# A change to a kernel

A Trainium2 kernel in Tile for eight cores. Each change is traced through the code before it is run; then its result is given, and at the end why.

## The inputs

From the reference program:

~~~python
kernel_name = 'mk_conv_seq_d1_conv_nchw256_07e6e9'
_drawn_inputs = setup_float32
def setup_float32(seed: int = 0):
    np.random.seed(seed)
    _w = jnp.asarray
    def _rec_inputs():
        import jax
        import jax.numpy as jnp
        _gk = jax.random.key(0)
        x = -0.0002422 + 1 * jax.random.normal(jax.random.fold_in(_gk, 1), (64, 256, 64, 25), jnp.float32)
        return x
    x = _rec_inputs()
    def _L0_conv_setup():
        import jax, jax.numpy as jnp
        import numpy as np
        PSP_SIZES = (1, 4, 8, 16)
        def conv1x1(x, w, b):
            return jnp.einsum('bctv,oc->botv', x, w) + b[None, :, None, None]
        def psp(feats):
            n, c, t, v = feats.shape
            f = feats.reshape(n * v, c, t)
            outs = []
            for s in PSP_SIZES:
                p = f.reshape(n * v, c, s, t // s).mean(axis=-1)
                outs.append(p.reshape(n, c, s * v))
            return jnp.concatenate(outs, axis=-1)
        key = jax.random.key(0)
        ks = jax.random.split(key, 8)
        B, C, T, V = (64, 256, 64, 25)
        C2 = C // 2
        std = 0.02
        return {'x': jax.random.normal(ks[0], (B, C, T, V), dtype=jnp.float32), 'g_w': jax.random.normal(ks[1], (C2, C), dtype=jnp.float32) * std, 'g_b': jnp.zeros((C2,), dtype=jnp.float32), 'theta_w': jax.random.normal(ks[2], (C2, C), dtype=jnp.float32) * std, 'theta_b': jnp.zeros((C2,), dtype=jnp.float32), 'W_w': jax.random.normal(ks[3], (C, C2), dtype=jnp.float32) * std, 'W_b': jnp.zeros((C,), dtype=jnp.float32), 'bn_gamma': jnp.ones((C,), dtype=jnp.float32), 'bn_beta': jnp.zeros((C,), dtype=jnp.float32), 'bn_mean': jnp.zeros((C,), dtype=jnp.float32), 'bn_var': jnp.ones((C,), dtype=jnp.float32)}
    _L0_conv_all = _L0_conv_setup()
    _L0_conv_in = {k: v for k, v in _L0_conv_all.items() if k in ('g_w', 'g_b', 'theta_w', 'theta_b', 'W_w', 'W_b', 'bn_gamma', 'bn_beta', 'bn_mean', 'bn_var', )}
    del _L0_conv_all
    return {
        "x": x,
        "L0_conv_g_w": _L0_conv_in["g_w"],
        "L0_conv_g_b": _L0_conv_in["g_b"],
        "L0_conv_theta_w": _L0_conv_in["theta_w"],
        "L0_conv_theta_b": _L0_conv_in["theta_b"],
        "L0_conv_W_w": _L0_conv_in["W_w"],
        "L0_conv_W_b": _L0_conv_in["W_b"],
        "L0_conv_bn_gamma": _L0_conv_in["bn_gamma"],
        "L0_conv_bn_beta": _L0_conv_in["bn_beta"],
        "L0_conv_bn_mean": _L0_conv_in["bn_mean"],
        "L0_conv_bn_var": _L0_conv_in["bn_var"],
    }
def setup_float32(seed=0):
    import zlib
    import numpy as np
    out = dict(_drawn_inputs(seed))
    spreads = {'L0_conv_g_b': (0.0, 0.8),
     'L0_conv_theta_b': (0.0, 0.1),
     'L0_conv_W_b': (0.0, 0.1),
     'L0_conv_bn_gamma': (1.0, 0.2),
     'L0_conv_bn_beta': (0.0, 0.1),
     'L0_conv_bn_mean': (0.0, 0.1),
     'L0_conv_bn_var': (1.0, 0.2)}
    factors = {'L0_conv_g_w': 8.0, 'L0_conv_theta_w': 8.0, 'L0_conv_W_w': 8.0}
    for name, (base, spread) in spreads.items():
        noise = np.random.default_rng([zlib.crc32(name.encode()), seed]).standard_normal(out[name].shape)
        drawn = base * np.exp(spread * noise) if base else spread * noise
        out[name] = jnp.asarray(drawn.astype(out[name].dtype))
    for name, factor in factors.items():
        out[name] = (out[name] * factor).astype(out[name].dtype)
    return out
def setup_inputs():
    return {k: jnp.asarray(v).astype(jnp.bfloat16) for k, v in setup_float32(0).items()}
~~~

## The kernel

This version passes the check below.

~~~python
import concourse.tile as tile
from concourse import mybir, bass, masks
from concourse.libnrt import CoreAddress, get_dma_mask_from_physical, logical_to_physical_core_id
BF = mybir.dt.bfloat16
F32 = mybir.dt.float32
ET = mybir.EngineType
ACTF = mybir.ActivationFunctionType
ALU = mybir.AluOpType
AX = mybir.AxisListType
P = 128
NB = 8
N = 1600
H = 800
Q = 400
NS = 2
ST = 6
def build(NB, R, off, flex=True):
    ops = {}
    def op(key, engs, deps, pr, acq=None, rel=None, t0=0.0):
        ops[key] = dict(key=key, engs=engs, deps=deps, pr=pr, acq=acq, rel=rel, t0=t0)
    A, D, G, E = "A", "D", "G", "P"
    MM = 0.205
    for b in range(NB):
        B = b * R - (off['s0'] if b == 0 else 0) - (off['s1'] if b == 1 else 0)
        x0 = [4.4, 5.4] if b == 0 else [7.0 + 2.45 * b] * 2
        for h in range(2):
            op(("th", b, h), {E: 4 * MM}, [("tw",)] if b == 0 else ([("f", b - 1, 11 if b == 1 else off["gth"])] + ([("f", b - 2, 11)] if b > 1 else [])), B + off["th"] + h, acq=("th", b, h), t0=x0[h])
            op(("the", b, h), {A: .81, D: .96} if flex else {A: .81}, [("th", b, h)], B + off["th"] + h + .5, rel=("th", b, h), t0=(6.5 if b == 0 else 0))
        if b == 0:
            for h in range(2):
                op(("g", b, h), {E: 4 * MM}, [("gw",)], B + off["pp"] + h, acq=("g", b, h), t0=x0[h])
                op(("s4", b, h), {D: .9}, [("g", b, h)], B + off["pp"] + h + .5, rel=("g", b, h))
            op(("ph4", b), {A: .52}, [("s4", b, 0), ("s4", b, 1)], B + off["pp"] + 2, t0=6.5)
        else:
            for k in range(2):
                for i in range(3):
                    op(("x4", b, k, i), {G: 1.0 if i == 2 else 1.16}, ([("x4", b, k, i - 1)] if i else ([("x4", b, 0, 2)] if k else ([("f", b - 1, off["gx"]), ("x4", b - 1, 1, 2)] if b > 1 else [("ph4", 0)]))) + ([("pp", b - 1)] if b > 1 and i == 2 else []), B + off["x4"] + k + .3 * i, t0=x0[1])
            op(("pp", b), {E: 2 * MM}, [("x4", b, 1, 2), ("x4", b, 0, 2)], B + off["pp"], acq=("pp", b))
            op(("ph4", b), {A: .48, D: .5} if flex else {A: .48}, [("pp", b)] + [("f", b - 2, 11), ("pg", b - 2)] if b > 1 else [("pp", b)], B + off["pp"] + .5, rel=("pp", b))
        psd = [.56, .67, .39, .42, .27, .20, .25]
        for i in range(7):
            op(("ps", b, i), {G: psd[i]}, [("ph4", b)] if i == 0 else [("ps", b, {1: 0, 2: 0, 3: 2, 4: 2, 5: 4, 6: 5}[i])] + ([("f", b - 2, 11), ("pg", b - 2)] if b > 1 else []) + ([("ps", b - 1, 6)] if b and i == 0 else []), B + off["ps"] + .3 * i)
        op(("pg", b), {E: .45}, [("ps", b, i) for i in range(7)], B + off["pg"], acq=("pg", b))
        op(("gt", b), {D: .47}, [("pg", b)] + ([("gs", b - 2, 1, 0), ("gs", b - 2, 1, 1)] if b > 1 else []), B + off["pg"] + .5, rel=("pg", b))
        for u in range(12):
            t, h = divmod(u, 2)
            dp = [("the", b, h), ("ph4", b)] + ([("ps", b, 1)] if t >= 3 else []) + ([("ps", b, 3), ("ps", b, 6)] if t >= 4 else [])
            if u: dp.append(("f", b, u - 1))
            op(("f", b, u), {E: 2 * MM}, dp, B + off["f"] + u * off["fs"], acq=("f", b, u))
            op(("m", b, u), {D: .9}, [("f", b, u)], B + off["f"] + u * off["fs"] + .1)
            op(("x", b, u), {A: .905}, [("m", b, u)] + ([("y", b - 2, h, t)] if b > 1 else []), B + off["f"] + u * off["fs"] + .2, rel=("f", b, u))
        for gi, (t0, t1) in enumerate(((0, 4), (4, 6))):
            o = B + off["st%d" % gi]
            n = (b, gi)
            us = range(2 * t0, 2 * t1)
            fast = b in (0, NB - 1) and gi == 1
            C = D if fast else G
            op(("mt",) + n, {D: .15}, [("m", b, u) for u in us] + ([("gs", b - 2, gi, 0), ("gs", b - 2, gi, 1)] if b > 1 else []), o)
            op(("d",) + n, {C: .2}, [("mt",) + n], o)
            op(("w",) + n, {A: .1}, [("d",) + n], o)
            op(("q",) + n, {C: .2}, [("w",) + n] + [("x", b, u) for u in us], o)
            op(("zt",) + n, {C: .2}, [("q",) + n], o)
            op(("rz",) + n, {D: .11}, [("zt",) + n], o)
            op(("rr",) + n, {C: .2}, [("rz",) + n], o)
            for h in range(2):
                op(("gs", b, gi, h), {D: .34} if fast and h == 0 else {G: .99 if gi == 0 else .57}, [("rr",) + n, ("gt", b)] + ([("y", b - 1, h, t1 - 1)] if b else []), o + .1 * h)
        for h in range(2):
            for t in range(6):
                op(("y", b, h, t), {E: 2 * MM}, [("gs", b, 0 if t < 4 else 1, h), ("x", b, 2 * t + h)] + ([("y", b, h, t - 1)] if t else []), B + off["y"] + h + .1 * t, acq=("y", b, h) if t == 0 else None)
            op(("ym", b, h), {D: .9}, [("y", b, h, 5)], B + off["y"] + 1 + h)
            op(("yx", b, h), {A: .905}, [("ym", b, h)] + ([("z", b - 1, h, 0), ("z", b - 1, h, 1)] if b else []), B + off["y"] + 1.1 + h, rel=("y", b, h))
        o = B + off["z"]
        op(("yt", b), {D: .15}, [("ym", b, 0), ("ym", b, 1)], o)
        op(("yw", b), {A: .1}, [("yt", b)], o)
        op(("yq", b), {D: .2}, [("yw", b), ("yx", b, 0), ("yx", b, 1)], o)
        op(("yr", b), {D: .32}, [("yq", b)], o)
        for h in range(2):
            op(("wr", b, h), {D: .2}, [("yr", b)] + ([("ct",)] if b == 0 else [("z", b - 1, h, 0), ("z", b - 1, h, 1)]), o + .1)
            for k in range(2):
                if b in (0, NB - 1):
                    op(("zd", b, h, k), {E: 2 * MM}, [("ct",)] + [("y", b, hh, 5) for hh in range(2)], o + .2 + h + .1 * k, acq=("z", b, h, k))
                    op(("z", b, h, k), {E: 2 * MM}, [("zd", b, h, k), ("wr", b, h), ("yx", b, h)], o + .2 + h + .1 * k)
                else:
                    op(("z", b, h, k), {E: 4 * MM}, [("wr", b, h), ("yx", b, h)], o + .2 + h + .1 * k, acq=("z", b, h, k))
                op(("ze", b, h, k), {A: .81, D: .96}, [("z", b, h, k)], o + .3 + h + .1 * k, rel=("z", b, h, k))
        op(("send", b), {G: .7}, [("ze", b, h, k) for h in range(2) for k in range(2)], o + 2)
        if b + 2 < NB:
            op(("cred", b), {G: .5}, [("send", b + 1)], B + off["f"] + 100, t0=0)
            ops[("cred", b)]["delay"] = off["cred"]
    op(("tw",), {D: .2}, [], -100, t0=4.2)
    op(("gw",), {D: .2}, [], -100, t0=5.1)
    op(("c1",), {G: 3.5}, [], 8, t0=9)
    op(("ctp",), {E: .42}, [("c1",)], 9, acq=("ct",))
    op(("ct",), {D: .2}, [("ctp",)], 9, rel=("ct",))
    return ops
def plan(ops, nslots=4, reserve=1, fmax=3, win=.15, thr=2):
    LAT = {("P", "D"): .2, ("P", "A"): .2, ("P", "G"): .2}
    succ = {k: [] for k in ops}
    nd = {}
    ready = {}
    for k, o in ops.items():
        o["deps"] = list(dict.fromkeys(o["deps"]))
        nd[k] = len(o["deps"])
        for d in o["deps"]:
            succ[d].append(k)
        ready[k] = {e: o["t0"] for e in o["engs"]}
    avail = {k: None for k in ops if nd[k] == 0}
    free = {e: 0.0 for e in "PADG"}
    slots = {i: 0.0 for i in range(nslots)}
    held = {}
    out = []
    while avail:
        best = None
        nfreeF = sum(1 for k in held if k[0] == "f")
        cand = []
        for k in avail:
            o = ops[k]
            for e in o["engs"]:
                st = max(free[e], ready[k][e])
                if o["acq"]:
                    if not slots: continue
                    if k[0] == "f" and (nfreeF >= fmax or len(slots) < reserve + 1): continue
                    st = max(st, min(slots.values()))
                cand.append((st, o["pr"], k, e))
        st0 = min(c[0] for c in cand)
        st, pr, k, e = min(((max(c[0], st0), c[1], c[2], c[3], c[0]) for c in cand if c[0] <= st0 + 1e-9), key=lambda c: c[1])[:4]
        o = ops[k]
        alts = [c for c in cand if c[3] == e and c[1] < pr - thr and c[0] < st + win and not (ops[c[2]]["acq"])]
        if alts:
            st, pr, k, e = min(alts, key=lambda c: c[1]); o = ops[k]
        en = st + o["engs"][e]
        free[e] = en
        sl = None
        if o["acq"]:
            sl = min(slots, key=lambda i: slots[i])
            del slots[sl]
            held[o["acq"]] = sl
        if o["rel"]:
            s = held.pop(o["rel"])
            slots[s] = en + .06
        del avail[k]
        out.append((st, en, e, k, sl))
        for d in succ[k]:
            nd[d] -= 1
            for e2 in ready[d]:
                l = LAT.get((e, e2), .12) if e2 != e else (0.0 if e == "P" else .1 if e in "G" else 0.06)
                ready[d][e2] = max(ready[d][e2], en + l + ops[d].get("delay", 0))
            if nd[d] == 0:
                avail[d] = None
    assert len(out) == len(ops), len(out)
    out.sort(key=lambda r: r[0])
    return out
OFF = {'th': -9.4, 'x4': -10.33, 'pp': -7.69, 'ps': 1.73, 'pg': -4.16, 'f': -3.61, 'fs': 1.27, 'st0': 5.77, 'st1': 6.62, 'y': 18.44, 'z': 19.26, 'cred': 9, 's0': 0.19, 's1': -0.85, 'gth': 7, 'gx': 2, 'win': 0.15, 'thr': 0, 'R': 16.56, 'rs': 0, 'fm': 2}
def sched():
    ops = build(NB, OFF["R"], OFF)
    order = plan(ops, 4, OFF["rs"], OFF["fm"], OFF["win"], OFF["thr"])
    took, held = {}, []
    for t0, t1, e, key, sl in order:
        if ops[key]["acq"]:
            took[ops[key]["acq"]] = sl, t0
        if ops[key]["rel"]:
            held.append(took.pop(ops[key]["rel"]) + (t1 + 0.1,))
    return order, held
def input_shard_spec():
    return {"x": (("core_a", "core_b", "hbm"), None, None, None)}
def _peer(arm, rank):
    lg = arm.logical - arm.logical % 8 + rank
    ph = logical_to_physical_core_id(lg, arm.node_id_4)
    return ph, CoreAddress.from_physical(ph)
def kernel(tc, ins, outs):
    nc = tc.nc
    out = outs[0]
    pre = "L0_conv_"
    xv = ins["x"][:].rearrange("b (k p) t v -> b p k (t v)", p=P)
    ov = out[:].rearrange("b (k p) t v -> b p k (t v)", p=P)
    import contextlib
    with contextlib.ExitStack() as es:
        pool = lambda name, bufs: es.enter_context(tc.sbuf_pool(name=name, bufs=bufs))
        cst = pool("cst", 1)
        rp = pool("recvp", 1)
        wk = pool("wk", 1)
        psp = es.enter_context(tc.psum_pool(name="psp", bufs=1))
        recv = [rp.tile([P, 7, 2, N], BF, name=f"recv{i}") for i in range(NS)]
        xt = [rp.tile([P, 2, N], BF, name=f"x{b}") for b in range(NB)]
        ps = [psp.tile([P, 2, 512], F32, name=f"ps{i}") for i in range(4)]
        two = lambda shape, dt, n: [wk.tile(shape, dt, name=f"{n}{i}") for i in range(2)]
        es.enter_context(tc.manual_schedule())
        for h in range(2):
            nc.sync.dma_start(out=xt[0][:, :, h * H:(h + 1) * H], in_=xv[0][:, :, h * H:(h + 1) * H])
        gw = cst.tile([P, 256], BF, name="gw")
        tw = cst.tile([P, 256], BF, name="tw")
        ww = cst.tile([P, 2, P], BF, name="ww")
        vec = cst.tile([P, 12], BF, name="vec")
        vf = cst.tile([P, 12], F32, name="vf")
        nc.scalar.dma_start(out=tw[:], in_=ins[pre + "theta_w"][:])
        nc.scalar.dma_start(out=gw[:], in_=ins[pre + "g_w"][:])
        cols = {}
        c = 0
        for nm in ("theta_b", "g_b"):
            nc.gpsimd.dma_start(out=vf[:, c:c + 1], in_=ins[pre + nm][:].rearrange("(p o) -> p o", o=1))
            cols[nm] = c
            c += 1
        ident = cst.tile([P, P], BF, name="ident")
        masks.make_identity(nc, ident[:])
        nc.sync.dma_start(out=ww[:], in_=ins[pre + "W_w"][:].rearrange("(k p) c -> p k c", p=P))
        for nm in ("W_b", "bn_gamma", "bn_beta", "bn_mean", "bn_var"):
            nc.sync.dma_start(out=vec[:, c:c + 2], in_=ins[pre + nm][:].rearrange("(k p) -> p k", p=P),
                              allow_slow_non_contiguous=True)
            cols[nm] = c
            c += 2
        for b in range(1, NB):
            nc.sync.dma_start(out=xt[b][:], in_=xv[b])
        V = lambda nm, n=2: vf[:, cols[nm]:cols[nm] + n]
        tb = V("theta_b", 1)
        gb = V("g_b", 1)
        gwT = cst.tile([P, 2, P], BF, name="gwT")
        twT = cst.tile([P, 2, P], BF, name="twT")
        wT = cst.tile([P, 256], BF, name="wT")
        wsc = cst.tile([P, 2, P], BF, name="wsc")
        diag = cst.tile([P, 2, P], BF, name="diag")
        ve = cst.tile([P, 2], F32, name="ve")
        half = cst.tile([P, 2], F32, name="half")
        inv = cst.tile([P, 2], F32, name="inv")
        scl = cst.tile([P, 2], F32, name="scl")
        zb = cst.tile([P, 2], F32, name="zb")
        warm = cst.tile([P, 1], F32, name="warm")
        wz = cst.tile([P, 128], BF, name="wz")
        nc.vector.memset(wz[:], 0.0)
        nc.vector.memset(half[:], -0.5)
        nc.scalar.activation(warm[:], half[:, 0:1], ACTF.Exp)
        phis = two([P, ST * P], BF, "phi")
        for t in phis:
            nc.vector.memset(t[:, 725:], 0.0)
        def spin(n, i):
            for _ in range(n):
                nc.tensor.matmul(ps[i][:, 1, 400:512], wz[:, :P], wz[:, :112], start=True, stop=True)
        for _ in range(32):
            nc.tensor.matmul(ps[3][:, 0, :P], wz[:, :P], wz[:], start=True, stop=True)
        f32v = lambda i: ps[i][:, :, :Q]
        bfv = lambda i, t: ps[i][:, 0].bitcast(BF)[:, :t * P].rearrange("p (t q) -> p t q", t=t)
        v2 = lambda ap: ap.rearrange("p (j q) -> p j q", j=2)
        act = nc.scalar
        dve = nc.vector
        gp = nc.gpsimd
        mm = nc.tensor.matmul
        th = two([P, 2, H], BF, "th")
        gT = two([P, ST, P], BF, "gT")
        E = two([P, ST, 2, H], BF, "E")
        x4 = wk.tile([P, 2, Q], BF, name="x4")
        ta = wk.tile([P, Q], F32, name="ta")
        tb2 = wk.tile([P, Q], F32, name="tb2")
        s8 = wk.tile([P, 200], F32, name="s8")
        s16 = wk.tile([P, 100], F32, name="s16")
        s32 = wk.tile([P, 50], F32, name="s32")
        s64 = wk.tile([P, 25], F32, name="s64")
        gs = wk.tile([P, 2, ST, P], BF, name="gs")
        Ey = wk.tile([P, 2, H], BF, name="Ey")
        wr = wk.tile([P, 2, 256], BF, name="wr")
        nm = wk.tile([P, NB, ST, 2], F32, name="nm")
        zs = wk.tile([P, NB, ST, 2], F32, name="zs")
        nmy = wk.tile([P, NB, 2], F32, name="nmy")
        zy = wk.tile([P, NB, 2], F32, name="zy")
        st = {n: two([P, ST] + ([2] if n in "dwqr" else []), F32, "st" + n) for n in "mdwqzur"}
        sy = {n: two([P, 2 if n in "wqr" else 1], F32, "sy" + n) for n in "mwqzur"}
        slot = {}
        def run(key, e, sl, cc):
            k0, b, a = key[0], key[1] if len(key) > 1 else None, key[2:]
            eng = {"A": act, "D": dve, "G": gp}.get(e)
            if k0 in ("tw", "gw"):
                src, dst = (tw, twT) if k0 == "tw" else (gw, gwT)
                i = 0 if k0 == "tw" else 1
                pt = bfv(i, 2)
                for k in range(2):
                    nc.tensor.transpose(pt[:, k], src[:, k * P:(k + 1) * P], ident[:])
                dve.tensor_copy(dst[:], pt)
            elif k0 == "c1":
                gp.tensor_copy(vf[:, 2:], vec[:, 2:])
                gp.tensor_scalar(ve[:], V("bn_var"), 1e-5, None, ALU.add)
                gp.tensor_tensor(inv[:], ve[:], half[:], ALU.pow)
                gp.tensor_tensor(scl[:], inv[:], V("bn_gamma"), ALU.mult)
                gp.tensor_tensor(zb[:], V("W_b"), V("bn_mean"), ALU.subtract)
                gp.tensor_tensor(zb[:], zb[:], scl[:], ALU.mult)
                gp.tensor_tensor(zb[:], zb[:], V("bn_beta"), ALU.add)
                for k in range(2):
                    sb = scl[:, k:k + 1].to_broadcast([P, P])
                    gp.tensor_tensor(wsc[:, k], ww[:, k], sb, ALU.mult)
                    gp.tensor_tensor(diag[:, k], ident[:], sb, ALU.mult)
            elif k0 == "ctp":
                slot[("ct",)] = sl
                for k in range(2):
                    nc.tensor.transpose(bfv(sl, 2)[:, k], wsc[:, k], ident[:])
            elif k0 == "ct":
                dve.tensor_copy(v2(wT[:]), bfv(slot[key], 2))
            elif k0 in ("th", "g"):
                h, = a
                slot[key] = sl
                w = twT if k0 == "th" else gwT
                for k in range(2):
                    for j in range(2):
                        mm(ps[sl][:, j, :Q], w[:, k], xt[b][:, k, h * H + j * Q:h * H + (j + 1) * Q],
                           start=(k == 0), stop=(k == 1))
            elif k0 == "the":
                src, dst = f32v(slot[("th", b) + a]), v2(th[b % 2][:, a[0]])
                if e == "A":
                    act.activation(dst, src, ACTF.Identity, bias=tb)
                else:
                    dve.tensor_scalar(dst, src, tb, None, ALU.add)
            elif k0 == "s4":
                h, = a
                dve.tensor_reduce(v2(ta[:, h * 200:(h + 1) * 200]),
                                  f32v(slot[("g", b, h)]).rearrange("p j (q f) -> p j q f", f=4), AX.X, ALU.add)
            elif k0 == "x4":
                k, i = a
                xr = xt[b][:, k].rearrange("p (q f) -> p q f", f=4)
                if i == 0:
                    gp.tensor_tensor(ta[:], xr[:, :, 0], xr[:, :, 1], ALU.add)
                elif i == 1:
                    gp.tensor_tensor(tb2[:], xr[:, :, 2], xr[:, :, 3], ALU.add)
                else:
                    gp.tensor_tensor(x4[:, k], ta[:], tb2[:], ALU.add)
            elif k0 == "pp":
                slot[key] = sl
                for k in range(2):
                    mm(ps[sl][:, 0, :Q], gwT[:, k], x4[:, k], start=(k == 0), stop=(k == 1))
            elif k0 == "ph4":
                src = ta[:] if b == 0 else ps[slot[("pp", b)]][:, 0, :Q]
                dst = phis[b % 2][:, 0:400]
                if e == "A":
                    act.activation(dst, src, ACTF.Identity, bias=gb, scale=0.25)
                else:
                    dve.tensor_scalar(dst, src, 0.25, gb, ALU.mult, ALU.add)
            elif k0 == "ps":
                phi = phis[b % 2]
                r = lambda ap: ap.rearrange("p (q f) -> p q f", f=2)
                add = lambda o, i: gp.tensor_tensor(o, r(i)[:, :, 0], r(i)[:, :, 1], ALU.add)
                i, = a
                if i == 0:
                    add(s8[:], phi[:, 0:400])
                elif i == 1:
                    gp.tensor_scalar(phi[:, 400:600], s8[:], 0.5, None, ALU.mult)
                elif i == 2:
                    add(s16[:], s8[:])
                elif i == 3:
                    gp.tensor_scalar(phi[:, 600:700], s16[:], 0.25, None, ALU.mult)
                elif i == 4:
                    add(s32[:], s16[:])
                elif i == 5:
                    add(s64[:], s32[:])
                else:
                    gp.tensor_scalar(phi[:, 700:725], s64[:], 1.0 / 16, None, ALU.mult)
            elif k0 == "pg":
                slot[key] = sl
                for t in range(ST):
                    nc.tensor.transpose(bfv(sl, ST)[:, t], phis[b % 2][:, t * P:(t + 1) * P], ident[:])
            elif k0 == "gt":
                dve.tensor_copy(gT[b % 2][:], bfv(slot[("pg", b)], ST))
            elif k0 == "f":
                slot[key] = sl
                t, h = divmod(a[0], 2)
                for j in range(2):
                    mm(ps[sl][:, j, :Q], phis[b % 2][:, t * P:(t + 1) * P], th[b % 2][:, h, j * Q:(j + 1) * Q],
                       start=True, stop=True)
            elif k0 == "m":
                t, h = divmod(a[0], 2)
                dve.tensor_reduce(nm[:, b, t, h:h + 1], f32v(slot[("f", b) + a]), AX.XY, ALU.max, negate=True)
            elif k0 == "x":
                t, h = divmod(a[0], 2)
                act.activation(v2(E[b % 2][:, t, h]), f32v(slot[("f", b) + a]), ACTF.Exp,
                               bias=nm[:, b, t, h:h + 1], accum_out=zs[:, b, t, h:h + 1])
            elif k0 in ("mt", "d", "w", "q", "zt", "rz", "rr"):
                t0, t1 = ((0, 4), (4, 6))[a[0]]
                g = t1 - t0
                T = {n: st[n][b % 2][:, t0:t1] for n in st}
                nmv, zsv = nm[:, b, t0:t1], zs[:, b, t0:t1]
                bc = lambda ap: ap.unsqueeze(2).to_broadcast([P, g, 2])
                if k0 == "mt":
                    dve.tensor_tensor(T["m"], nmv[:, :, 0], nmv[:, :, 1], ALU.min)
                elif k0 == "d":
                    eng.tensor_tensor(T["d"], bc(T["m"]), nmv, ALU.subtract)
                elif k0 == "w":
                    act.activation(T["w"], T["d"], ACTF.Exp)
                elif k0 == "q":
                    eng.tensor_tensor(T["q"], T["w"], zsv, ALU.mult)
                elif k0 == "zt":
                    eng.tensor_tensor(T["z"], T["q"][:, :, 0], T["q"][:, :, 1], ALU.add)
                elif k0 == "rz":
                    dve.reciprocal(T["u"], T["z"])
                else:
                    eng.tensor_tensor(T["r"], T["w"], bc(T["u"]), ALU.mult)
            elif k0 == "gs":
                gi, h = a
                t0, t1 = ((0, 4), (4, 6))[gi]
                eng.tensor_tensor(gs[:, h, t0:t1], gT[b % 2][:, t0:t1],
                                  st["r"][b % 2][:, t0:t1, h:h + 1].to_broadcast([P, t1 - t0, P]), ALU.mult)
            elif k0 == "y":
                h, t = a
                if t == 0:
                    slot[("y", b, h)] = sl
                for j in range(2):
                    mm(ps[slot[("y", b, h)]][:, j, :Q], gs[:, h, t], E[b % 2][:, t, h, j * Q:(j + 1) * Q],
                       start=(t == 0), stop=(t == ST - 1))
            elif k0 == "ym":
                h, = a
                dve.tensor_reduce(nmy[:, b, h:h + 1], f32v(slot[("y", b, h)]), AX.XY, ALU.max, negate=True)
            elif k0 == "yx":
                h, = a
                act.activation(v2(Ey[:, h]), f32v(slot[("y", b, h)]), ACTF.Exp,
                               bias=nmy[:, b, h:h + 1], accum_out=zy[:, b, h:h + 1])
            elif k0 in ("yt", "yw", "yq", "yr"):
                T = {n: sy[n][b % 2][:] for n in sy}
                if k0 == "yt":
                    dve.tensor_tensor(T["m"], nmy[:, b, 0:1], nmy[:, b, 1:2], ALU.min)
                elif k0 == "yw":
                    act.activation(T["w"], nmy[:, b], ACTF.Exp, scale=-1.0, bias=T["m"])
                elif k0 == "yq":
                    dve.tensor_tensor_reduce(T["q"], T["w"], zy[:, b], 1.0, 0.0, ALU.mult, ALU.add, T["z"])
                else:
                    dve.reciprocal(T["u"], T["z"])
                    dve.tensor_scalar(T["r"], T["w"], T["u"], None, ALU.mult)
            elif k0 == "wr":
                h, = a
                dve.tensor_scalar(wr[:, h], wT[:], sy["r"][b % 2][:, h:h + 1], None, ALU.mult)
            elif k0 in ("zd", "z"):
                h, k = a
                if sl is not None:
                    slot[("z",) + key[1:]] = sl
                i = slot[("z",) + key[1:]]
                if sl is not None:
                    for j in range(2):
                        mm(ps[i][:, j, :Q], diag[:, k], xt[b][:, k, h * H + j * Q:h * H + (j + 1) * Q], start=True, stop=False)
                if k0 == "z":
                    for j in range(2):
                        mm(ps[i][:, j, :Q], wr[:, h, k * P:(k + 1) * P], Ey[:, h, j * Q:(j + 1) * Q], start=False, stop=True)
            elif k0 == "ze":
                h, k = a
                src, dst = f32v(slot[("z", b, h, k)]), v2(xt[b][:, k, h * H:(h + 1) * H])
                if e == "A":
                    act.activation(dst, src, ACTF.Relu, bias=zb[:, k:k + 1])
                else:
                    dve.tensor_scalar(dst, src, zb[:, k:k + 1], 0.0, ALU.add, ALU.max)
            elif k0 == "send":
                send(b, cc)
            elif k0 == "cred":
                credits(b, cc)
            else:
                assert 0, key
        def credits(b, cc):
            if b + NS >= NB:
                return
            credit = cc.sems[7 * NS:]
            for arm in tc.SwitchCoreId([ET.Pool], n=128):
                if arm.logical % 8 == 0:
                    pl = b % NS
                    for s in range(1, 8):
                        ph, ca = _peer(arm, s)
                        m = get_dma_mask_from_physical(arm.pa.phys, ph)
                        cc.remote_sem_update(credit[pl], pid=ca.pnc, routing_id=ca.rid, dma_engine_mask=m & -m,
                                             release=[recv[pl][:, s - 1]])
        def send(b, cc):
            z = xt[b]
            data = cc.sems[:7 * NS]
            credit = cc.sems[7 * NS:]
            sl = b % NS
            for arm in tc.SwitchCoreId([ET.Pool, ET.SP], n=128):
                rank = arm.logical % 8
                me = arm.pa
                if rank == 0:
                    nc.sync.dma_start(out=ov[b], in_=z[:])
                    for s in range(1, 8):
                        ph, _ = _peer(arm, s)
                        tot = bin(get_dma_mask_from_physical(ph, me.phys)).count("1")
                        cc.wait_inc(data[sl * 7 + s - 1], tot, acquire=[recv[sl][:, s - 1]])
                        nc.sync.dma_start(out=ov[s * NB + b], in_=recv[sl][:, s - 1])
                else:
                    ph0, p0 = _peer(arm, 0)
                    m = get_dma_mask_from_physical(me.phys, ph0)
                    if b >= NS:
                        cc.wait_inc(credit[sl], 1, block_collective=True)
                    cc.remote_dma(recv[sl][:, rank - 1], z[:], remote_sem=data[sl * 7 + rank - 1],
                                  pid=p0.pnc, routing_id=p0.rid, dma_engine_mask=m)
        with tc.collective(replica_groups=[list(range(8))], sems=8 * NS, shared_outs=[r[:] for r in recv]) as cc:
            end = 0.0
            order, held = sched()
            for t0, t1, e, key, sl in order:
                if e == "P":
                    idle = [i for i in range(4) if not any(i == j and a < t0 and z > end for j, a, z in held)]
                    if t0 - end > 0.3 and end > 0 and idle:
                        spin(int((t0 - end - 0.15) / 0.075), idle[0])
                    end = t1
                run(key, e, sl, cc)
~~~

## The check

Each version is built for the chip and then run in the instruction-level simulator with its race detector on. The run must end, and the outputs must be finite and agree with the reference within bounds. A version can fail by a data race, a semaphore race, a deadlock, NaN or inf, wrong values, a read of memory that it has not written, or a refusal by the build. The simulator fills memory that was never written with NaN and refuses most reads of bytes that still belong to an earlier tile. Tile gives a tile its slot at its first write; tiles of one tag take their slots in the order in which the code first writes them, while other ready work may be reordered; a deadlock over slots is found when the kernel is built.

## Change 1, to the kernel above

~~~diff
--- before.py
+++ after.py
@@ -85,8 +85,9 @@
                 op(("ze", b, h, k), {A: .81, D: .96}, [("z", b, h, k)], o + .3 + h + .1 * k, rel=("z", b, h, k))
         op(("send", b), {G: .7}, [("ze", b, h, k) for h in range(2) for k in range(2)], o + 2)
         if b + 2 < NB:
-            op(("cred", b), {G: .5}, [("send", b + 1)], B + off["f"] + 100, t0=0)
-            ops[("cred", b)]["delay"] = off["cred"]
+            for i in range(2):
+                op(("cred", b, i), {G: .4}, [("send", b + i)], B + off["f"] + 100)
+                ops[("cred", b, i)]["delay"] = (13, 2.5)[i]
     op(("tw",), {D: .2}, [], -100, t0=4.2)
     op(("gw",), {D: .2}, [], -100, t0=5.1)
     op(("c1",), {G: 3.5}, [], 8, t0=9)
@@ -441,21 +442,21 @@
             elif k0 == "send":
                 send(b, cc)
             elif k0 == "cred":
-                credits(b, cc)
+                credits(b, a[0], cc)
             else:
                 assert 0, key
-        def credits(b, cc):
-            if b + NS >= NB:
-                return
-            credit = cc.sems[7 * NS:]
+        def credits(b, part, cc):
+            credit, mine = cc.sems[7 * NS:8 * NS], cc.sems[8 * NS]
+            pl = b % NS
             for arm in tc.SwitchCoreId([ET.Pool], n=128):
                 if arm.logical % 8 == 0:
-                    pl = b % NS
-                    for s in range(1, 8):
+                    who = ((1, 2, 3), (4, 5, 6, 7))[part]
+                    for s in who:
                         ph, ca = _peer(arm, s)
                         m = get_dma_mask_from_physical(arm.pa.phys, ph)
                         cc.remote_sem_update(credit[pl], pid=ca.pnc, routing_id=ca.rid, dma_engine_mask=m & -m,
-                                             release=[recv[pl][:, s - 1]])
+                                             local_sem=mine, release=[recv[pl][:, s - 1]])
+                    cc.wait_inc(mine, len(who), acquire_for_writing=[recv[pl][:, s - 1] for s in who])
         def send(b, cc):
             z = xt[b]
             data = cc.sems[:7 * NS]
@@ -465,12 +466,15 @@
                 rank = arm.logical % 8
                 me = arm.pa
                 if rank == 0:
-                    nc.sync.dma_start(out=ov[b], in_=z[:])
+                    if b == 0:
+                        nc.sync.dma_start(out=ov[b], in_=z[:])
                     for s in range(1, 8):
                         ph, _ = _peer(arm, s)
                         tot = bin(get_dma_mask_from_physical(ph, me.phys)).count("1")
                         cc.wait_inc(data[sl * 7 + s - 1], tot, acquire=[recv[sl][:, s - 1]])
                         nc.sync.dma_start(out=ov[s * NB + b], in_=recv[sl][:, s - 1])
+                    if b:
+                        nc.sync.dma_start(out=ov[b], in_=z[:])
                 else:
                     ph0, p0 = _peer(arm, 0)
                     m = get_dma_mask_from_physical(me.phys, ph0)
@@ -478,7 +482,7 @@
                         cc.wait_inc(credit[sl], 1, block_collective=True)
                     cc.remote_dma(recv[sl][:, rank - 1], z[:], remote_sem=data[sl * 7 + rank - 1],
                                   pid=p0.pnc, routing_id=p0.rid, dma_engine_mask=m)
-        with tc.collective(replica_groups=[list(range(8))], sems=8 * NS, shared_outs=[r[:] for r in recv]) as cc:
+        with tc.collective(replica_groups=[list(range(8))], sems=8 * NS + 1, shared_outs=[r[:] for r in recv]) as cc:
             end = 0.0
             order, held = sched()
             for t0, t1, e, key, sl in order:
~~~

### Trace

1. The hunks in order.
- `build`: one op `("cred", b)` becomes `("cred", b, 0)` and `("cred", b, 1)` on the planner's G row. They depend on `send b` and `send b+1`, with delays of 13 and 2.5. This alters plan order only.
- `run`: `a[0]` is passed on to `credits`.
- `credits`: updates go to ranks 1-3 or 4-7. Each gets `local_sem=mine`, and then comes `cc.wait_inc(mine, len(who), acquire_for_writing=...)`. It touches `credit[pl]`, the new semaphore `cc.sems[16]`, and `recv[pl]` slices 0-2 or 3-6.
- `send`: on rank 0 the store of `z` to `ov[b]` moves behind the seven receive stores when `b > 0`.
- `tc.collective`: `sems` goes from 16 to 17.

2. Indices. NS = 2, so data is `sems[0:14]`, credit in `credits` is `sems[14:16]`, and `mine` is `sems[16]`, the last of 17. In `send`, `credit = cc.sems[7 * NS:]` now has three members, but it is indexed by `sl = b % NS`, 0 or 1, so it never reaches `mine`. The early `return` in `credits` is gone, and its job is done by `if b + 2 < NB:`, which creates ops for b = 0..5 only. `key[2:]` is `(i,)`, so `a[0]` exists. The parts (1,2,3) and (4,5,6,7) name every peer once. Closed.

3. Does `mine` count right? Each update uses `dma_engine_mask=m & -m`, a single bit. On the peer, `cc.wait_inc(credit[sl], 1, ...)` already expects one increment for such an update. If the local semaphore counts the same way, part 0 adds 3 against `len(who)` = 3, and part 1 adds 4 against 4. The builder's body for `local_sem` is not printed; the mask is the only multiplier visible.

4. Can increments of different parts meet one wait on `mine`? Both parts are emitted in arms over `[ET.Pool]`. Part 0 of b issues three updates and then waits for all three on the same engine, so the next part's updates are issued after that wait. Trip (0,0): 0 to 3. Trip (0,1): 4 more. Last trip (5,1): 4 more, a total of 6 × 7 = 42. Every batch is fully consumed before the next starts, so no wait can be filled by a later batch. Closed by `cc.wait_inc(mine, len(who), ...)` at the end of each part.

5. Can one peer's credit semaphore hold two credits? Rank 0 updates peer s on `credit[pl]` for b, and again for b+2. The second is emitted after `send b+2` (part 0 depends on it directly, part 1 on `send b+3`). Its `release=[recv[pl][:, s - 1]]` follows the store that reads data b+2. That data left peer s only after the peer's `cc.wait_inc(credit[sl], 1, block_collective=True)`. So credit b is consumed before credit b+2 is sent. Closed.

6. Is an early credit safe for the bytes? Part 0 for b = 0 now goes out before `send 1`. The receive stores of batch 0 are `nc.sync.dma_start(out=ov[s * NB + b], in_=recv[sl][:, s - 1])`. The Trainium skill's DMA page says a DMA's data is done only at its full semaphore count, so the update has to wait for that count rather than for issue. The `release` list names exactly the slice that the store reads, as in the old single credit. The credit therefore moves earlier only in emission order, and the read still comes first. For slices 3-6 the same list holds in part 1.

7. Does `acquire_for_writing` collide with the peer's write? After the credit, peer s may already be writing the slice while rank 0 passes the wait on `mine`. No printed line between this acquire and the next data wait reads or writes `recv[pl]` on rank 0: the next touch is `cc.wait_inc(data[...], tot, acquire=[recv[sl][:, s - 1]])` in `send b+2`, and then the store. As an ordering mark the acquire moves no bytes. Whether the builder books it as an access is not printed, so this stays a residual risk.

8. Can Pool order deadlock? `send b+2` on rank 0 waits for data that ranks 1-7 send only after credit b. The planner has no edge from `cred` to `send b+2`, so the plan must place both parts first by time. Part 0 is ready at `send b` + .7 + 13, before `send b+1`, about 16.56 later. Part 1 is ready at `send b+1` + .7 + 2.5, leaving about 13 before `send b+2`. The old credit had a delay of 9, leaving about 7.

9. Priority is the danger: `B + off["f"] + 100` loses every tie on G. Pool load for a middle batch:
- `x4`: 2 × 3.32 = 6.64
- `ps`: 2.76
- `d`, `q`, `zt`, `rr`: 8 × .2 = 1.6
- `gs`: 2 × (.99 + .57) = 3.12
- `send`: .7
- two credits: .8

The sum is 15.62 of 16.56. The old sum was 15.32 with one credit of .5. The planner picks the earliest start, so any gap on G takes a ready credit. The Pool chains wait on others: `x4` on `("f", b - 1, off["gx"])`, `rr` on `rz`, `q` on the exps, each leaving holes. The `alts` line lets a lower-priority-number op pass only when it starts within `win` = .15. A hole longer than that is enough, and part 1 has about 13 units of time to find one. A late slip beyond `send b+2` looks unlikely, though the full plan is not simulated here.

10. Does the wait inside `credits` itself block? Rank 0's Pool waits on its own sem updates, whose release waits for SP stores of batch b. Those stores wait for data b from the peers. The peers need credit b-2, whose parts precede `send b` by step 9. Trip b = 0 and 1: the peers need no credit (`if b >= NS`). Middle trip b = 3: credit 1 was sent earlier. Last, `cred 5`: data 5 needs credit 3. No cycle. Other ranks skip this arm because of `arm.logical % 8 == 0`.

11. The moved store. For b = 0 the order is unchanged. For b = 1..7 `ov[b]` is stored after the seven receive stores on SP. Its source `xt[b]` belongs to one batch and no later op writes it; the last writers are the `ze` ops, on which `send` depends. Destinations `ov[b]` and `ov[s * 8 + b]` are disjoint. No receive wait depends on the own store, so neither order can block.

12. Does the altered plan break a buffer elsewhere? Extra G time shifts starts, but reuse is mostly guarded by edges: `ta` through `("x4", b, 0, 2)`, `x4` through `("pp", b - 1)`, `gs` through `("y", b - 1, h, t1 - 1)`. PSUM slots are released by `rel` before re-acquisition. Spin banks are recomputed from `held` by `sched()`. No shape or space grows.

13. Weighing. No certain fault was found. The riskiest new access is the early credit for slices 0-2, closed by `release=[recv[pl][:, s - 1]]`. Next come the acquire of a slice that a peer may be writing, and the planner placing part 1 after `send b+2`, which would hang. The printed counts balance and the windows are wide, so the forecast is a pass.

Verdict before the run: it passes the check (chance of passing: 70 in 100).

### Result

The version failed with a semaphore race.

~~~text
concourse.bass_interp.WorkerRaceCondition: Worker process crashed during simulation: 1 (exit code 1)
Worker 1 raised bass_rust.SemaphoreRace: SP (I-27233) waits for semaphore $117 collective_16_88 >= 3, which can be met by Pool (I-1028) (incremented it to 1), Pool (I-1029) (incremented it to 2), Pool (I-1030) (incremented it to 3) and also by Pool (I-2365) (incremented it to 12), Pool (I-2366) (incremented it to 13), Pool (I-2367) (incremented it to 14): on hardware the wait may pass after either.
~~~

## Trying a fix

Step 4 of the trace closes this wrongly. Here `cc.wait_inc(mine, len(who), ...)`, without `block_collective=True`, executes nothing, so it does not hold Pool before the next part's updates. Parts add 3, 4, 3, 4, so `mine` passes 3, 7, 10, 14. Counts 1 to 3 fit part (0,0); 12 to 14 are likely the last three updates of (1,1), if the plan keeps that order. Nothing makes those come after the SP wait for 3, nor after the first three increments have landed. SP's wait likely belongs to the store in `send` of batch 2, whose slice was named in `acquire_for_writing`. The lines that set it off are `local_sem=mine` and that declaration. A repair can take either ordered rounds or no shared local count. Rank 0 writes no `recv` slice itself, and the peer's next write is already ordered by `release`, credit and `data`, so the local count guards nothing and goes, leaving both parts and the moved store.

~~~diff
--- before.py
+++ after.py
@@ -447,5 +447,5 @@
                 assert 0, key
         def credits(b, part, cc):
-            credit, mine = cc.sems[7 * NS:8 * NS], cc.sems[8 * NS]
+            credit = cc.sems[7 * NS:]
             pl = b % NS
             for arm in tc.SwitchCoreId([ET.Pool], n=128):
@@ -456,6 +456,5 @@
                         m = get_dma_mask_from_physical(arm.pa.phys, ph)
                         cc.remote_sem_update(credit[pl], pid=ca.pnc, routing_id=ca.rid, dma_engine_mask=m & -m,
-                                             local_sem=mine, release=[recv[pl][:, s - 1]])
-                    cc.wait_inc(mine, len(who), acquire_for_writing=[recv[pl][:, s - 1] for s in who])
+                                             release=[recv[pl][:, s - 1]])
         def send(b, cc):
             z = xt[b]
@@ -483,5 +482,5 @@
                     cc.remote_dma(recv[sl][:, rank - 1], z[:], remote_sem=data[sl * 7 + rank - 1],
                                   pid=p0.pnc, routing_id=p0.rid, dma_engine_mask=m)
-        with tc.collective(replica_groups=[list(range(8))], sems=8 * NS + 1, shared_outs=[r[:] for r in recv]) as cc:
+        with tc.collective(replica_groups=[list(range(8))], sems=8 * NS, shared_outs=[r[:] for r in recv]) as cc:
             end = 0.0
             order, held = sched()
~~~

The racing semaphore is gone, and the remaining update has the form that the passing kernel used: one credit per peer and batch, released after the store of that slice. The semaphore total returns to 16, with indices 0 to 15 in use. The remaining risk is a second fault that the first one hid, in the earlier place of the first credit part or in the moved store. The data and credit chain orders the first, and no later op writes the source of the second, so a pass is likely. Chance of passing: 87 in 100.

The patched version passed the check.

The run confirms that the race goes once the shared count is gone; the patched version was not run on a chip. It does not show which SP instruction made the wait. The link to the store in `send` of batch 2 stays a guess. The patch cures the ambiguity, since no wait on `mine` is left, and keeps both credit parts and the moved store. It gives up the local count of rank 0's own updates. The three hunks were run only together.

## Why change 1 failed

By the tools' settled rule, a `cc.wait_inc` on a semaphore of `cc.sems` without `block_collective=True` only declares a count. Later writes of the buffers in `acquire_for_writing=` wait for it, while Pool and the updates of the next parts, which release other slices, do not. For a `>=` wait on equal increments, as here, an increment that the wait did not count is safe only when it is ordered after that wait or after the increments that the wait counted.

Before the change no local semaphore named by the kernel counted these updates. A slice was protected by `release=[recv[pl][:, s - 1]]` on the update, by the peer's blocking wait for `credit[sl]`, and by rank 0's wait on `data` before its store. The patched version rests on the same three. On a chip this early pass would do no harm by the printed lines, and only the checker objects.

The trace in hindsight. Step 4 asked the right question and closed it wrongly. It said that a part "issues three updates and then waits for all three on the same engine". The contrast with the peers' `cc.wait_inc(credit[sl], 1, block_collective=True)` was there to be seen in the printed lines.

Step 10 repeats the error in "Rank 0's Pool waits on its own sem updates". Step 7 makes it too in "rank 0 passes the wait on `mine`". It named the data wait in `send b+2` as the next touch of the slice and left the acquire as a residual risk, without asking whether a later instruction would wait for the count. Step 13 then took the balanced counts as a reason to expect a pass, although a balanced total does not order one batch after another.

The total of 42 in step 4 and the Pool sums of step 9 recount correctly. The new op order and the moved `ov[b]` store also stand in the patched version.

To carry over. When several batches of remote updates add to one local semaphore, check whether each intermediate `cc.wait_inc` really holds the next batch. Without `block_collective=True` it does not by itself on a semaphore of `cc.sems`, and the count is then sound only where something else orders the later increments after the wait or after the increments that it counted. If other waits already protect the buffers, the local count can go.
